# A change to a kernel

A Trainium2 kernel in raw Bass. Each change is traced through the code before it is run; then its result is given, and at the end why.

## The inputs

From the reference program:

~~~python
kernel_name = 'mk_sandwich_d2_jaxref_r4_1eff1b'
~~~

The reference program's inputs, by name, type and shape:

~~~text
L0_attn_x: float32 [8, 1024, 256]
L0_attn_Wq1: float32 [256, 256]
L0_attn_Wq2: float32 [256, 256]
L0_attn_Wk1: float32 [256, 256]
L0_attn_Wk2: float32 [256, 256]
L0_attn_Wv: float32 [256, 512]
L0_attn_Wo: float32 [512, 256]
L0_attn_lq1: float32 [16, 16]
L0_attn_lk1: float32 [16, 16]
L0_attn_lq2: float32 [16, 16]
L0_attn_lk2: float32 [16, 16]
L0_ffn_W1: float32 [1024, 256]
L0_ffn_b1: float32 [1024]
L0_ffn_W2: float32 [256, 1024]
L0_ffn_b2: float32 [256]
L1_attn_W1: float32 [256, 512]
L1_attn_b1: float32 [512]
L1_attn_W2: float32 [256, 256]
L1_attn_b2: float32 [256]
L1_attn_conv_shared_weight: float32 [16, 15]
L1_ffn_gate_w: float32 [16, 256]
L1_ffn_gate_b: float32 [16]
L1_ffn_We1: float32 [16, 256, 128]
L1_ffn_be1: float32 [16, 128]
L1_ffn_We2: float32 [16, 128, 256]
L1_ffn_be2: float32 [16, 256]
L1_ffn_We3: float32 [16, 256, 128]
L1_ffn_be3: float32 [16, 128]
L1_ffn_ws1: float32 [256, 256]
L1_ffn_bs1: float32 [256]
L1_ffn_ws2: float32 [256, 256]
L1_ffn_bs2: float32 [256]
L1_ffn_ws3: float32 [256, 256]
L1_ffn_bs3: float32 [256]
~~~

## The kernel

This version passes the check below. Parts that the changes do not touch are left out, as marked.

~~~python
import math
from contextlib import ExitStack
import concourse.bass as bass
from concourse import mybir
F32, BF16, U32, F32R = mybir.dt.float32, mybir.dt.bfloat16, mybir.dt.uint32, mybir.dt.float32r
ALU, ACT, AX = mybir.AluOpType, mybir.ActivationFunctionType, mybir.AxisListType
P = 128
B, S, E = 8, 1024, 256
H, D = 16, 16
VD = 2 * D
VC = VD
VO = VD + 1
EC = E // P
GT = 4
GN = GT * P
G = B * S // GN
GB = S // GN
SB = S // P
MATS = 4
# ... lines 20 to 23 left out
NE, NG, INTER, NSH = 16, 4, 128, 2
NX = NE + NSH
EPG = NE // NG
TT = 2 * P
EPS = 1e-5
LAM_INIT = 0.8 - 0.6 * math.exp(-0.3 * (12 - 1))
MASKED = -1e30
BIG = 1e30
class Chain:
    def __init__(self, eng, sem, per_turn=0):
        self.eng, self.sem, self.per, self.base, self.n = eng, sem, per_turn, 0, 0
    def turn(self, g):
        assert self.n in (0, self.per), (self.n, self.per)
        self.base, self.n = g * self.per, 0
    def mark(self, ins):
        ins.then_inc(self.sem, 1)
        self.n += 1
    def wait(self):
        self.eng.wait_ge(self.sem, self.base + self.n)
    def link(self, ins):
        self.mark(ins)
        self.wait()
# ... lines 46 to 69 left out
class Mem:
    def __init__(self, nc, ctx, tag):
        self.nc, self.ctx, self.tag, self.own = nc, ctx, tag, []
    def sb(self, name, shape, dt=F32):
        return self.ctx.enter_context(self.nc.sbuf_tensor(f"{self.tag}_{name}", shape, dt))
    def ps(self, name, shape=(P, 512)):
        return self.ctx.enter_context(self.nc.psum_tensor(f"{self.tag}_{name}", list(shape), F32))
    def sem(self, name):
        self.own.append(self.nc.semaphore(f"{self.tag}_{name}").__enter__())
        return self.own[-1]
# ... lines 80 to 96 left out
def bcast(ap, shape):
    return ap.to_broadcast(shape)
# ... lines 99 to 220 left out
def project(nc, I, C, x_in, parts, values):
# ... lines 222 to 224 left out
    with ExitStack() as ctx:
# ... lines 226 to 229 left out
        stats, mv, var, rstd = m.sb("stats", [P, GT, 6]), m.sb("mv", [P, GT, 2]), m.sb("var", [P, GT]), m.sb("rstd", [P, GT])
# ... lines 231 to 233 left out
        TQ = 4
# ... lines 235 to 237 left out
        tp = [m.ps(f"tp{i}") for i in range(2)]
# ... lines 239 to 268 left out
        def _(pool):
# ... lines 270 to 272 left out
                nc.gpsimd.tensor_tensor(rstd[:], var[:], C["neghalf"][:, 0:GT], ALU.pow).then_inc(rstd_ready, 1)
            def ternary(n, q):
                w, exact = (C[k][:].rearrange("p c n -> p (c n)")[:, q * TW:(q + 1) * TW] for k in (("w1t", "w1r"), ("w2t", "w2r"))[n])
                done = Chain(pool, tern_steps)
# ... lines 277 to 365 left out
        def _(pe):
            def transposes(g):
                pe.wait_ge(xn_ready, g + 1)
                if g:
                    pe.wait_ge(xl_ready, g * EC)
                for c in range(EC):
                    for t in range(GT):
                        ins = nc.tensor.transpose(tp[c][:, t * P:(t + 1) * P], xn[:, t, c * P:(c + 1) * P], C["ident"][:])
                    ins.then_inc(tp_ready, 1)
# ... lines 375 to 401 left out
def attend(nc, I, C, parts, values, heads):
    PARTS6 = [(0, 0), (0, 1), (1, 0), (1, 1), (0, 2), (2, 0)]
    KR = len(PARTS6) * D
    SL = 4
    T = B * H // 2
    HB = GN // P
# ... lines 408 to 413 stand in the diff
    NST = NGR * len(BLOCKS)
    DIAG = [g for g, (half, j, off) in enumerate(GROUPS) if j >= HB * half]
    SUMS = [HB * 2, NGR]
    ITEMS = [(a, mp, i, c) for a in range(2) for mp in range(2) for k in range(HB)
             for i, c in ((HB + k, 0), (k, 0), (HB + k, 1))]
    NI = len(ITEMS)
    NM = 4 * SB
    RING = [("max", n) for n in range(NI)]
    for before, step in ((35, ("turn", 0)), (6, ("rows", 0)), (4, ("turn", 1))):
        RING.insert(before, step)
    RING_AT = [20, 22, 22, 22, 24, 25, 25, 26, 28, 29, 30, 31, 33, 34, 34, 37, 37, 37, 39, 39, 40, 41, 42, 42, 46, 47,
# ... lines 425 to 441 stand in the diff
    with ExitStack() as ctx:
        m = Mem(nc, ctx, "att")
        ops = m.sb("ops", [KR + 3, SL, 2, MATS, S], BF16)
        va = m.sb("va", [P, SL, 2, SB, VC])
        pr = m.sb("p", [P, R, 4, GN])
        mcol = m.sb("mcol", [P, 2, 2, NM])
        mneg = m.sb("mneg", [NM, 2, P])
        mpart = m.sb("mpart", [NM, 3, P], BF16)
# ... lines 450 to 468 stand in the diff
        block = ctx.enter_context(nc.Block())
        @block.sync
# ... lines 471 to 476 stand in the diff
                sp.dma_start(va[:, s].rearrange("p a t v -> p a (t v)"), vd[t]).then_inc(loaded[s], 16)
            def place(t, s):
                sp.wait_ge(mp_ready, t + 1)
                for k in range(3):
                    for a in range(2):
# ... lines 482 to 496 stand in the diff
                    load(t + 3, (t + 3) % SL)
                if t + 1 < T:
                    place(t + 1, (t + 1) % SL)
# ... lines 500 to 509 stand in the diff
                a, mp, i, c = ITEMS[n]
                k, s = RING_NO["max", t, n], t % SL
                if k >= NB:
                    pe.wait_ge(ring_read, k - NB + 1)
                w, diag = min(GN, (i + 1) * P - c * GN), i // HB == c
                ins = nc.tensor.matmul(ring[k % NB][:, 0:w], ops[0:KR, s, a, mp, i * P:(i + 1) * P],
                                       ops[0:KR, s, a, 2 + mp, c * GN:c * GN + w], start=True, stop=not diag)
                if diag:
                    ins = nc.tensor.matmul(ring[k % NB][:, w - P:w], C["identb"][:], C["mask"][:], start=False, stop=True)
                ins.then_inc(ring_ready, 1)
            def max_rows(t):
                k = RING_NO["rows", t, 0]
                pe.wait_ge(max_joined, t + 1)
                pe.wait_ge(ring_read, k - NB + 1)
                nc.tensor.transpose(ring[k % NB][0:NM, 0:P], mcol[:, t % 2, 0], C["ident"][:]).then_inc(ring_ready, 1)
            def turn_sums(t, x):
                k = RING_NO["turn", t, x]
                pe.wait_ge(o_copied, 2 * t + x + 1)
                pe.wait_ge(ring_read, k - NB + 1)
                for b in range(HB):
                    ins = nc.tensor.transpose(ring[k % NB][:, b * P:(b + 1) * P], ot[:, x, b * P:(b + 1) * P], C["ident"][:])
                ins.then_inc(ring_ready, 1)
            def scores(t, n):
                (half, j, off), (a, mp), s = GROUPS[n // 4], BLOCKS[n % 4], t % SL
                if t * NST + n >= NS:
                    pe.wait_ge(exp_done, t * NST + n - NS + 1)
                nc.tensor.matmul(stp[(t * NST + n) % NS][:, off:GN], ops[:, s, a, 2 + mp, j * P:(j + 1) * P],
                                 ops[:, s, a, mp, half * GN + off:(half + 1) * GN], start=True, stop=True).then_inc(st_ready, 1)
            def pv(t, g):
                half, j, off = GROUPS[g]
                if j == 0 and (t or not half):
                    pe.wait_ge(o_copied, 2 * t + 1 - half)
                pe.wait_ge(exp_done, t * NST + 4 * g + 4)
                if g in DIAG:
                    pe.wait_ge(masked, t * len(DIAG) + DIAG.index(g) + 1)
                for b, (a, mp) in enumerate(BLOCKS):
                    row = b * VC
                    ins = nc.tensor.matmul(op[row:row + VC, off:GN], va[:, t % SL, a, j, :], pr[:, g % R, b, off:GN],
                                           start=(j == 0), stop=(j == HB * (half + 1) - 1), tile_position=(0, row))
                ins.then_inc(pv_done, 1)
            pe.wait_ge(loaded[0], LOADS)
# ... lines 551 to 566 stand in the diff
                            if PV_AT[g] == late * NST + n and 0 <= t - late < T:
# ... lines 568 to 574 stand in the diff
                                elif kind == "rows":
                                    max_rows(pair)
                                else:
                                    turn_sums(pair, x)
        @block.scalar
        def _(act):
            def copy_o(t, x):
                act.wait_ge(pv_done, t * NGR + SUMS[x])
# ... lines 583 to 588 stand in the diff
                    off = GROUPS[g][2]
                    if t < T:
                        if b == 0 and t * NGR + g >= R:
                            act.wait_ge(pv_done, t * NGR + g - R + 1)
                        act.wait_ge(st_ready, t * NST + n + 1)
                        act.activation(pr[:, g % R, b, off:GN], stp[(t * NST + n) % NS][:, off:GN], ACT.Exp, scale=SCALE).then_inc(exp_done, 1)
                    for x in range(2):
                        late, at_ = divmod(COPY_AT[x], NST)
                        if n == at_ and 0 <= t - late < T:
# ... lines 598 to 631 stand in the diff
                        d = pr[:, g % R, :, off:off + P]
                        pool.affine_select(out=d, in_=d, compare_op=ALU.is_ge, fill=0.0, base=0,
                                           pattern=[[0, 4], [1, P]], channel_multiplier=-1).then_inc(masked, 1)
        @block.vector
        def _(v):
            mc, nch = Chain(v, mp_steps, 3), Chain(v, norm_steps, 2)
            def reduce_item(t, n):
                a, mp, i, c = ITEMS[n]
                k, col = RING_NO["max", t, n], (2 * a + mp) * SB + i
                v.wait_ge(ring_ready, k + 1)
                v.tensor_reduce(mcol[:, t % 2, c, col:col + 1], ring[k % NB][:, 0:min(GN, (i + 1) * P - c * GN)],
                                AX.X, ALU.max).then_inc(ring_read, 1)
                if n == NI - 1:
                    join_chunks(t, k)
            def join_chunks(t, k):
                v.wait_ge(ring_read, k + 1)
                one, two = (mcol[:, t % 2, c].rearrange("p (h i) -> p h i", i=SB)[:, :, HB:SB] for c in range(2))
                v.tensor_tensor(one, one, two, ALU.max).then_inc(max_joined, 1)
            def max_parts(t):
# ... lines 651 to 655 left out
                v.tensor_scalar(mneg[:, 0], ring[k % NB][0:NM, 0:P], -1.0, None, ALU.mult).then_inc(ring_read, 1)
                v.wait_ge(ring_read, k + 1)
# ... lines 658 to 663 left out
            def norm(t, x):
# ... lines 665 to 667 left out
                if k >= 2:
                    v.wait_ge(joined, 2 * (k - 1))
                if k:
                    v.wait_ge(ring_read, RING_NO["turn", t - 1 + x, 1 - x] + 1)
                o = ring[no % NB][:].rearrange("p (b m w) -> p b m w", b=HB, m=4)
                nch.link(v.reciprocal(rl[:], o[:, :, :, VR]))
                lam = C["neglam"][:, 2 * t:2 * t + 2]
                nch.link(v.tensor_tensor(rl[:, :, 1:4:2], rl[:, :, 1:4:2], bcast(lam.unsqueeze(1), [P, HB, 2]), ALU.mult))
                v.tensor_tensor(o12[:, k % 2], o[:, :, :, 0:VR], bcast(rl[:].unsqueeze(3), [P, HB, 4, VR]), ALU.mult).then_inc(ring_read, 1)
# ... lines 677 to 685 stand in the diff
                        if kind == "max":
                            reduce_item(pair, x)
                        elif kind == "rows":
                            max_parts(pair)
                        else:
                            norm(pair, x)
class Power:
    def __init__(self, C, before):
        self.asked, self.told, self.C, self.before = C["var_ready"], C["rstd_ready"], C, before
    def request(self, ins):
        ins.then_inc(self.asked, 1)
    def receive(self, v, k):
        v.wait_ge(self.told, self.before + k + 1)
    def ask(self, v, ins, k):
        self.request(ins)
        self.receive(v, k)
    def serve(self, nc, pool, var, rstd, k):
# ... lines 703 to 711 stand in the diff
    order = [(g, c) for g in range(2) for c in range(HC)] + [(0, HC + c) for c in range(EC)]
    for g in range(G):
        order += [(g + 2, c) for c in range(HC) if g + 2 < G] + [(g + 1, HC + c) for c in range(EC) if g + 1 < G]
    before = {one: n for n, one in enumerate(order)}
    last = {}
    for n, (g, c) in enumerate(order):
        last[g, c] = max([k for k in range(n) if order[k][1] % 2 == c % 2], default=None)
    return order, before, last
def merge_and_ffn(nc, I, C, heads, x_in, x_out):
    HC = H * VD // P
# ... lines 722 to 732 stand in the diff
        yn, yb, yf, xo = m.sb("yn", [P, GT, E]), m.sb("yb", [P, GT, E]), m.sb("yf", [P, GT, E]), m.sb("xo", [P, 2, GT, E])
        stats, mv = m.sb("stats", [P, 3, GT, 6]), m.sb("mv", [P, 3, GT, 2])
# ... lines 735 to 750 stand in the diff
        block = ctx.enter_context(nc.Block())
# ... lines 752 to 758 stand in the diff
                sp.wait_ge(out_ready, g + 1)
                sp.dma_start(at(og, g), xo[:, g % 2]).then_inc(x_stored[g % 2], 16)
            for g in range(2):
# ... lines 762 to 774 stand in the diff
                if g + 4 < G:
                    sp.wait_ge(x1_ready, g + 3)
                    load_x(g + 4)
            store(G - 1)
            for r in range(2):
                sp.wait_ge(x_stored[r], 16 * G // 2)
# ... lines 781 to 791 stand in the diff
            def bank_free(g, c):
                was = last[g, c]
                if was is None:
                    return
                pe.wait_ge(tp_copied, was + 1)
                if chunks[was][1] >= HC:
# ... lines 798 to 807 stand in the diff
                if g and t % 2 == 0:
                    pe.wait_ge(ya_read, 4 * (g - 1) + 2 * (t // 2) + 2)
                for c in range(HC):
                    ins = nc.tensor.matmul(ya[t // 2][:, t % 2 * E:(t % 2 + 1) * E], mt[:, c, t * P:(t + 1) * P],
                                           C["wo"][:, c], start=(c == 0), stop=(c == HC - 1))
                ins.then_inc(ya_ready, 1)
            def turn_x(g):
                pe.wait_ge(xn_ready, g + 1)
                for c in range(EC):
                    bank_free(g, HC + c)
                    for t in range(GT):
                        ins = nc.tensor.transpose(tp[c % 2][:, t * P:(t + 1) * P], xn[:, g % 2, t, c * P:(c + 1) * P], C["ident"][:])
                    ins.then_inc(tp_ready, 1)
# ... lines 821 to 846 left out
            for g in range(G):
# ... lines 848 to 856 left out
                        turn_x(g + 1)
                for t in range(GT):
# ... lines 859 to 869 stand in the diff
            def x_group(g):
                for c in range(EC):
                    act.wait_ge(tp_ready, turned(g, HC + c))
                    act.activation(xt[:, g % 2, c].bitcast(F32R), tp[c % 2][:], ACT.Copy).then_inc(tp_copied, 1)
            def scaled(dst, src, n, t):
                return act.activation(dst, src, ACT.Identity, bias=nmr[:, n, t:t + 1], scale=rstd[:, n, t:t + 1])
            def norm_merged(g):
                act.wait_ge(ya_scale, g + 1)
                if g:
                    act.wait_ge(x1_ready, g)
                for t in range(GT):
                    scaled(yn[:, t], ya[t // 2][:, t % 2 * E:(t % 2 + 1) * E], 0, t).then_inc(ya_read, 1)
            def norm_x(g):
                act.wait_ge(x1_scale, g + 1)
                if g >= 2:
                    act.wait_ge(tp_ready, turned(g - 2, NTP - 1))
                for t in range(GT):
                    ins = scaled(xn[:, g % 2, t], x1[:, g % 3, t], 1, t)
                ins.then_inc(xn_ready, 1)
# ... lines 889 to 895 left out
            def gelu(g, n):
                act.wait_ge(hid_ready, g * FM + n + 1)
                if g:
# ... lines 899 to 916 stand in the diff
                    if ahead and n in (0, 2):
                        merged(g + 2, n)
                        merged(g + 2, n + 1)
                    gelu(g, n)
                    if n == 3 and g + 1 < G:
                        norm_x(g + 1)
                    if n == 4 and g:
# ... lines 924 to 952 stand in the diff
            def scales(n, k, ready):
                power.receive(v, k)
                v.scalar_tensor_tensor(out=nmr[:, n], in0=mv[:, n, :, 0], scalar=-1.0, in1=rstd[:, n], op0=ALU.mult, op1=ALU.mult).then_inc(ready, 1)
            def merged_stats(g):
                v.wait_ge(ya_ready, (g + 1) * GT)
                spread(0, lambda t: ya[t // 2][:, t % 2 * E:(t % 2 + 1) * E])
            def merged_add(g):
                v.wait_ge(ya_read, 4 * (g + 1))
# ... lines 961 to 963 left out
                v.tensor_tensor(x1[:, g % 3], xs[:, g % 2], yn[:], ALU.add).then_inc(x1_ready, 1)
                v.wait_ge(x1_ready, g + 1)
                spread(1, lambda t: x1[:, g % 3, t])
            def x_low(g):
                for c in range(EC):
                    v.wait_ge(tp_copied, turned(g, HC + c))
                    v.tensor_tensor(xl[:, g % 2, c].bitcast(F32R), tp[c % 2][:], xt[:, g % 2, c], ALU.subtract).then_inc(xl_ready, 1)
# ... lines 971 to 973 left out
            def finish_stats(g):
                if g:
                    v.wait_ge(yf_ready, g)
                for n in range(2):
                    v.wait_ge(yo_ready, g * GT + 2 * n + 2)
                    v.tensor_tensor(yb[:, 2 * n:2 * n + 2], yo[n][:].rearrange("p (t e) -> p t e", t=2),
                                    bcast(C["b2"][:].unsqueeze(1), [P, 2, E]), ALU.add).then_inc(yo_read, 1)
# ... lines 981 to 985 left out
                    v.wait_ge(x_stored[g % 2], 16 * (g // 2))
                v.tensor_tensor(xo[:, g % 2], x1[:, g % 3], yf[:], ALU.add).then_inc(out_ready, 1)
# ... lines 988 to 1015 stand in the diff
                    low_part(g, n)
                if g + 1 < G:
                    x_low(g + 1)
# ... lines 1019 to 1021 left out
                    finish(g - 1)
# ... lines 1023 to 1030 stand in the diff
            finish_stats(G - 1)
            scales(2, nth["c", G - 1], y_scale)
            finish(G - 1)
def convolve(nc, I, C, x_in, x_out):
# ... lines 1035 to 1040 left out
    with ExitStack() as ctx:
# ... lines 1042 to 1051 left out
        stats, mv, var, rstd = m.sb("stats", [P, SB, 6]), m.sb("mv", [P, SB, 2]), m.sb("var", [P, SB]), m.sb("rstd", [P, SB])
        tap, yo = [m.ps(f"tap{i}") for i in range(NTL)], [m.ps(f"yo{i}") for i in range(2)]
        ap, gpp = m.ps("a"), m.ps("g")
        tp = [ap, gpp]
        x_loaded, x_stored = m.sems("x_loaded", 2), m.sems("x_stored", 2)
        (edges, in_stats, tap_done, out_stats, xn_ready, tp_ready, tp_copied, a_ready, g_ready, sig_done, glu_done,
         taps_ready, taps_read, acc_ready, yo_ready, yo_read, out_ready) = (m.sem(n) for n in (
             "edges", "in_stats", "tap_done", "out_stats", "xn_ready", "tp_ready", "tp_copied", "a_ready", "g_ready", "sig_done",
             "glu_done", "taps_ready", "taps_read", "acc_ready", "yo_ready", "yo_read", "out_ready"))
        power = Power(C, 4 * G)
        xg = x_in.rearrange("(b t p) e -> b p t e", p=P, t=SB)
        og = x_out.rearrange("(b t p) e -> b p t e", p=P, t=SB)
        block = ctx.enter_context(nc.Block())
        @block.sync
        def _(sp):
# ... lines 1067 to 1077 left out
            for dst, src, sem in expert_weights(I, C):
                sp.dma_start(dst, src).then_inc(sem, 16)
            turns(sp, B, 2, body)
            for r in range(2):
                sp.wait_ge(x_stored[r], 16 * (B // 2 + 1))
# ... lines 1083 to 1091 left out
        def _(pe):
            pe.wait_ge(C["s_conv"], 64)
            pe.wait_ge(edges, 2 + EC * NT)
            def gates(b):
                pe.wait_ge(xn_ready, b + 1)
                wait_pos(pe, glu_done, b * NTL)
                wait_pos(pe, sig_done, b * NTL)
                for n, (c, h) in enumerate(TILES):
                    wait_pos(pe, tp_copied, b * NTL + n - 1)
                    for t in range(GT):
                        ins = nc.tensor.transpose(tp[n % 2][:, t * P:(t + 1) * P], xn[:, h * GT + t, c * P:(c + 1) * P], C["ident"][:])
                    ins.then_inc(tp_ready, 1)
                pe.wait_ge(tp_copied, (b + 1) * NTL)
# ... lines 1105 to 1156 left out
                    v.tensor_scalar(dg[:, c, k], C["ident"][:], C["filt"][:, c, k:k + 1], None, ALU.mult).then_inc(edges, 1)
# ... lines 1158 to 1230 left out
def experts(nc, I, C, x_in, x_out):
    NT2 = (2 * B * S + NE * (TT - 1)) // TT
    REG = B * S + TT
    DUMP = NE * REG
    LEAST = 2 * B * S // TT
    NDUMP = NT2 - LEAST
    SPARE = DUMP - LEAST * TT
    TQ = TT // P
    XB = 4
    RW = E + XB
    XN, YB = 4, 3
    W3, W2, BE2, BI = 2 * INTER, 4 * INTER, 4 * INTER + E, 4 * INTER + 2 * E
    rows = nc.dram_tensor("moe_rows", (DUMP + NDUMP * TT, RW), F32, kind="Internal").ap()
    outs = nc.dram_tensor("moe_outs", (2 * B * S + XB * TT, E), F32, kind="Internal").ap()
    with ExitStack() as ctx:
        m = Mem(nc, ctx, "moe")
        sh = m.sb("sh", [P, G, GT, E])
        work = m.sb("work", [P, 2 * GT * E + XN * 2 * GT * RW + 2 * EC * GN + 4 * GN])
# ... lines 1249 to 1261 left out
        yo, sg, hg = second.take("r t e", r=XB, t=TQ, e=E), second.take("r n", r=2, n=TT), second.take("r n", r=2, n=TT)
# ... lines 1263 to 1268 left out
        stats, mv, var, rstd = m.sb("stats", [P, GT, 6]), m.sb("mv", [P, GT, 2]), m.sb("var", [P, GT]), m.sb("rstd", [P, 2, GT])
# ... lines 1270 to 1278 left out
        pos, base = m.sb("pos", [P, GT, NE]), m.sb("base", [P, NE])
# ... lines 1280 to 1283 left out
        steps, tile_no = m.sb("steps", [P, B * S // TT]), m.sb("tile_no", [P, 1])
# ... lines 1285 to 1291 left out
        tp, rt, ct, h1, h3 = bank[0:2], bank[2], bank[3], bank[4:6], bank[6:8]
# ... lines 1293 to 1296 left out
        (consts, own_steps, scale_ready, xn_ready, tp_ready, xt_ready, lg_ready, lg_shift, exp_done, weighed, sel_ready, cum_ready, slots_ready,
         h1_ready, h3_ready, silu_done, h_done, y_ready, sh_ready, zeros_stored, tab_ready, tabt_ready, rows_ready, w13_ready,
         xgt_ready, tx_ready, hx_ready, sx_done, gx_done, yx_ready, yo_ready, ids_set, ids_ready, yn_ready, out_ready) = (m.sem(n) for n in (
            "consts", "own_steps", "scale_ready", "xn_ready", "tp_ready", "xt_ready", "lg_ready", "lg_shift", "exp_done", "weighed", "sel_ready",
            "cum_ready", "slots_ready", "h1_ready", "h3_ready", "silu_done", "h_done", "y_ready", "sh_ready", "zeros_stored",
            "tab_ready", "tabt_ready", "rows_ready", "w13_ready", "xgt_ready", "tx_ready", "hx_ready", "sx_done", "gx_done",
            "yx_ready", "yo_ready", "ids_set", "ids_ready", "yn_ready", "out_ready"))
        power = Power(C, 4 * G + 2 * B)
        xw, sw = C["xw"], C["sw"]
        NC = 13
        xg_in = x_in.rearrange("(g t p) e -> g p t e", p=P, t=GT)
        yin = outs[0:2 * B * S].rearrange("(g t p k) e -> g p t k e", p=P, t=GT, k=2)
        og = x_out.rearrange("(g t p) e -> g p t e", p=P, t=GT)
        block = ctx.enter_context(nc.Block())
        @block.sync
        def _(sp):
# ... lines 1313 to 1323 left out
            for n in range(NDUMP):
                sp.dma_start(rows[DUMP + n * TT:DUMP + (n + 1) * TT].rearrange("(p t) e -> p (t e)", t=TQ), zero[:].rearrange("p t e -> p (t e)")).then_inc(zeros_stored, 16)
            for g in range(G - 2):
                sp.wait_ge(xn_ready, 2 * g + 2)
# ... lines 1328 to 1353 left out
        def _(pool):
            pool.memset(zero[:, :, 0:E], 0.0).then_inc(consts, 1)
            pool.iota(zero[:, :, E:RW], [[1, TQ], [TT, XB]], base=2 * B * S, channel_multiplier=TQ, allow_small_or_imprecise_dtypes=True).then_inc(consts, 1)
# ... lines 1357 to 1411 left out
        def _(pe):
# ... lines 1413 to 1419 left out
                        ins = nc.tensor.transpose(tp[c][:, t * P:(t + 1) * P], xn[:, g % XN, 0, t, c * P:(c + 1) * P], C["ident"][:])
# ... lines 1421 to 1472 left out
                ins = nc.tensor.matmul(tp[0][0:1, n * P:n * P + NT2], tab[0:NT2, n:n + 1], C["ident"][0:NT2, 0:NT2], start=True, stop=True)
# ... lines 1474 to 1476 left out
            def turn(i):
# ... lines 1478 to 1482 left out
                        ins = nc.tensor.transpose(tx[i % 2][:, c * TT + t * P:c * TT + (t + 1) * P], xg[:, i % XB, t, c * P:(c + 1) * P], C["ident"][:])
# ... lines 1484 to 1516 left out
        def _(act):
# ... lines 1518 to 1528 left out
            def normal(g):
# ... lines 1530 to 1532 left out
                for k in range(2):
                    for t in range(GT):
                        ins = act.activation(xn[:, g % XN, k, t, 0:E], xs[:, g % 2, t], ACT.Identity, bias=nmr[:, g % 2, t:t + 1],
                                             scale=rstd[:, g % 2, t:t + 1])
# ... lines 1537 to 1588 left out
        def _(v):
# ... lines 1590 to 1658 left out
            def keep(g):
# ... lines 1660 to 1719 left out
            def biased(i, one):
# ... lines 1721 to 1723 left out
                v.tensor_tensor(yo[:, i % XB], yx[i % 2][:].rearrange("p (t e) -> p t e", t=TQ),
                                bcast(part_of(one, BE2, BE2 + E).unsqueeze(1), [P, TQ, E]), ALU.add).then_inc(yo_ready, 1)
# ... lines 1726 to 1762 left out
def program(nc, I, out):
    with ExitStack() as ctx:
        m = Mem(nc, ctx, "c")
        C = {
            "filt": m.sb("filt", [P, EC, K]), "neglam": m.sb("neglam", [P, B * H]),
            "ident": m.sb("ident", [P, P]), "fold": m.sb("fold", [P, 2 * VO]),
            "thr": m.sb("thr", [P, 2, 2]), "identb": m.sb("identb", [P, P], BF16), "mask": m.sb("mask", [P, P], BF16),
            "tri_g": m.sb("tri_g", [P, NG, NG]), "neghalf": m.sb("neghalf", [P, H * GT]),
            "s_qkv": m.sem("s_qkv"), "s_ffn": m.sem("s_ffn"), "s_conv": m.sem("s_conv"), "s_moe": m.sem("s_moe"), "go": m.sem("go"),
            "var_ready": m.sem("var_ready"), "rstd_ready": m.sem("rstd_ready"),
            "sw": m.sb("sw", [P, NSH, 2 * EC * INTER + E]),
            "xb1": m.sb("xb1", [P, NX]), "xb3": m.sb("xb3", [P, NX]), "bs2": m.sb("bs2", [P, E]),
            "gw": m.sb("gw", [P, EC, NE]), "gb": m.sb("gb", [P, GT, NE]),
# ... lines 1776 to 1782 stand in the diff
            ffn = Mem(nc, until_ffn, "f")
            C["wo"], C["b1"], C["b2"] = ffn.sb("wo", [P, H * VD // P, E]), ffn.sb("b1", [P, FM]), ffn.sb("b2", [P, E])
# ... lines 1785 to 1836 left out
~~~

## The check

Each version is built for the chip and then run in the instruction-level simulator with its race detector on. The run must end, and the outputs must be finite and agree with the reference within bounds. A version can fail by a data race, a semaphore race, a deadlock, NaN or inf, wrong values, a read of memory that it has not written, or a refusal by the build. The simulator fills memory that was never written with NaN and refuses most reads of bytes that still belong to an earlier tile. The race detector takes semaphore waits and drains, with what follows from them, as order. Queue order serves between TensorE's matmuls and transposes, except in the row-tile case below; on another engine it does not order a compute instruction's write after an earlier compute instruction's read, whatever the distance. It also counts as data races, when nothing orders them, two engines on one PSUM bank and 32-partition quadrant, reads included; two matmuls from different row tiles of one tiling mode into one bank and quadrant; and two Pool instructions in which different Q7 cores both read or both write the same 16 partitions, the cores being counted from each operand's start partition. A wait on an engine's compute instruction covers its earlier compute instructions. Most reads of SBUF or PSUM bytes last written under another tensor's name are refused, padding included.

## Change 1, to the kernel above

~~~diff
--- before.py
+++ after.py
@@ -408,6 +408,7 @@
     SCALE = 1.0 / math.sqrt(D)
     VR = VC - 1
     R, NB, NS = 6, 4, 3
+    FIRST_BY_SP = 3
     GROUPS = [(half, j, max(0, j - HB * half) * P) for half in (1, 0) for j in range(HB * (half + 1))]
     NGR = len(GROUPS)
     BLOCKS = [(a, mp) for a in range(2) for mp in range(2)]
@@ -425,17 +426,16 @@
                47, 47, 48, 49, 49, 50, 51, 52, 53, 53, 54, 55, 55, 57, 59, 60, 60, 60, 61, 61, 64, 65, 65, 67, 67]
     PV_AT = [10, 10, 15, 21, 27, 27, 35, 35, 38, 44, 48, 48]
     COPY_AT = [35, 48]
-    JOIN_BEFORE = {0: 0, 2: 1}
+    SCALE_AT = 2
     def ring_step(t, k):
         kind, n = RING[k]
         pair = {"max": t + 2, "rows": t + 1, "turn": t - n}[kind]
-        return (kind, pair, n) if 0 <= pair < T else None
+        return (kind, pair, n) if 0 <= pair < T and (kind, t) != ("rows", -1) else None
     RING_NO = {}
     for n in range(NI):
         RING_NO["max", 0, n] = n
-        RING_NO["max", 1, n] = NI + 1 + n
     RING_NO["rows", 0, 0] = NI
-    for t in range(T + 1):
+    for t in range(-1, T + 1):
         for k in range(len(RING)):
             if ring_step(t, k):
                 RING_NO.setdefault(ring_step(t, k), len(RING_NO))
@@ -450,19 +450,21 @@
         ot = m.sb("ot", [P, 2, GN])
         rl = m.sb("rl", [P, HB, 4])
         o12 = m.sb("o12", [P, 2, HB, 4, VR])
-        ofin = m.sb("ofin", [P, 2, 2, SB, VD])
-        osum = m.sb("osum", [P, 2, HB, VC // 2])
+        ofin = m.sb("ofin", [P, 2, SB, 2, VD])
+        od = m.sb("od", [P, 2, 2, HB, VD])
+        osum = m.sb("osum", [P, 2, 2, HB, VC // 2])
+        orms = m.sb("orms", [P, 2, HB])
         ring = [m.ps(f"ring{i}") for i in range(NB)]
         stp = [m.ps(f"st{i}") for i in range(NS)]
         op = m.ps("pv")
         loaded, max_placed, o_stored = m.sems("loaded", SL), m.sems("max_placed", SL), m.sems("o_stored", 2)
         (ones_set, ring_ready, ring_read, max_joined, mp_steps, mp_ready, st_ready, exp_done, masked, pv_done, o_copied,
-         norm_steps, joined, summed, negated, head_ready) = (m.sem(n) for n in (
+         norm_steps, joined, summed, scaled, head_ready) = (m.sem(n) for n in (
              "ones_set", "ring_ready", "ring_read", "max_joined", "mp_steps", "mp_ready", "st_ready", "exp_done", "masked",
-             "pv_done", "o_copied", "norm_steps", "joined", "summed", "negated", "head_ready"))
+             "pv_done", "o_copied", "norm_steps", "joined", "summed", "scaled", "head_ready"))
         pd = parts.rearrange("k m (t a d) n -> t k d a m n", d=D, a=2)
         vd = values.rearrange("(t a) p n -> t p a n", a=2)
-        hd = heads.rearrange("(t a) p n -> t p a n", a=2)
+        hd = heads.rearrange("(b c) p (s h n) -> b h p c s n", c=GB, s=GT, h=H // 2)
         LOADS = 16 * (2 * len(PARTS6) * 2 + 1)
         PLACED = 16 * 6
         ctx.callback(cleared, nc, m)
@@ -471,6 +473,8 @@
         def _(sp):
             def load(t, s):
                 for n, (a, b) in enumerate(PARTS6):
+                    if t == 0 and n >= FIRST_BY_SP:
+                        continue
                     for side, part in ((0, a), (2, b)):
                         for mat in range(side, side + 2):
                             sp.dma_start(ops[n * D:(n + 1) * D, s, :, mat, :], pd[t, part, :, :, mat]).then_inc(loaded[s], 16)
@@ -482,15 +486,16 @@
                         sp.dma_start(ops[KR + k:KR + k + 1, s, a, 0:2, :], mpart[a * NM // 2:(a + 1) * NM // 2, k, :]).then_inc(max_placed[s], 16)
             def store(t, q):
                 sp.wait_ge(head_ready, 2 * (t + 1))
-                sp.dma_start(hd[t], ofin[:, q].rearrange("p a b v -> p a (b v)")).then_inc(o_stored[q], 16)
+                for c in range(GB):
+                    sp.dma_start(hd[t // (H // 2), t % (H // 2), :, c], ofin[:, q, c * GT:(c + 1) * GT].rearrange("p s a v -> p s (a v)")).then_inc(o_stored[q], 16)
             later = later_weights(I, C)
             for t in range(3):
                 load(t, t)
             sp.wait_ge(ones_set, 1)
             place(0, 0)
             for t in range(T):
-                if t >= 2:
-                    store(t - 2, t % 2)
+                if t >= 3:
+                    store(t - 3, (t - 3) % 2)
                 if t + 3 < T:
                     if t:
                         sp.wait_ge(pv_done, t * NGR)
@@ -500,10 +505,10 @@
                 if t < SL:
                     for dst, src, sem in later[t::SL]:
                         sp.dma_start(dst, src).then_inc(sem, 16)
-            for t in (T - 2, T - 1):
+            for t in (T - 3, T - 2, T - 1):
                 store(t, t % 2)
             for r in range(2):
-                sp.wait_ge(o_stored[r], 16 * (T // 2))
+                sp.wait_ge(o_stored[r], 16 * GB * (T // 2))
         @block.tensor
         def _(pe):
             def max_item(t, n):
@@ -551,16 +556,13 @@
             for n in range(NI):
                 max_item(0, n)
             max_rows(0)
-            pe.wait_ge(loaded[1], LOADS)
-            for n in range(NI):
-                max_item(1, n)
-            for t in range(T + 1):
-                if t < T:
+            for t in range(-1, T + 1):
+                if 0 <= t < T:
                     pe.wait_ge(max_placed[t % SL], PLACED * (t // SL + 1))
                 if t + 2 < T:
                     pe.wait_ge(loaded[(t + 2) % SL], LOADS * ((t + 2) // SL + 1))
                 for n in range(NST):
-                    if t < T:
+                    if 0 <= t < T:
                         scores(t, n)
                     for late in (1, 0):
                         for g in range(NGR):
@@ -568,7 +570,7 @@
                                 pv(t - late, g)
                     for late in (1, 0):
                         for k in range(len(RING)):
-                            if RING_AT[k] == late * NST + n and t >= late and ring_step(t - late, k):
+                            if RING_AT[k] == late * NST + n and t >= late - 1 and ring_step(t - late, k):
                                 kind, pair, x = ring_step(t - late, k)
                                 if kind == "max":
                                     max_item(pair, x)
@@ -583,6 +585,10 @@
                 if t:
                     act.wait_ge(ring_read, RING_NO["turn", t - 1, x] + 1)
                 act.activation(ot[:, x], op[:], ACT.Copy).then_inc(o_copied, 1)
+            for n in range(FIRST_BY_SP, len(PARTS6)):
+                for side in (0, 2):
+                    for mat in range(side, side + 2):
+                        act.dma_start(ops[n * D:(n + 1) * D, 0, :, mat, :], pd[0, PARTS6[n][side // 2], :, :, mat]).then_inc(loaded[0], 16)
             for t in range(T + 1):
                 for n in range(NST):
                     g, b = n // 4, n % 4
@@ -598,34 +604,45 @@
                             copy_o(t - late, x)
         @block.gpsimd
         def _(pool):
-            def join(t, x):
+            done = Chain(pool, summed)
+            steps = Chain(pool, scaled)
+            def add_up(t, x):
+                k = 2 * t + x
+                pool.wait_ge(ring_read, RING_NO["turn", t, x] + 1)
+                both = o12[:, k % 2].rearrange("p b (a m) w -> p a b m w", a=2)
+                for a in range(2):
+                    pool.tensor_tensor(od[:, 0, a, :, 0:VR], both[:, a, :, 0], both[:, a, :, 1], ALU.add).then_inc(joined, 1)
+                pool.wait_ge(joined, 2 * k + 2)
+                done.link(pool.tensor_tensor(od[:, 1, :, :, 0:VR], od[:, 0, :, :, 0:VR], od[:, 0, :, :, 0:VR], ALU.mult))
+                done.mark(pool.tensor_copy(osum[:, :, :, :, VR // 2:], od[:, :, :, :, VR // 2:VR // 2 + 1]))
+                done.link(pool.tensor_tensor(osum[:, :, :, :, 0:VR // 2], od[:, :, :, :, 0:VR // 2], od[:, :, :, :, VR // 2 + 1:VR], ALU.add))
+                for w in (8, 4, 2, 1):
+                    done.link(pool.tensor_tensor(osum[:, :, :, :, 0:w], osum[:, :, :, :, 0:w], osum[:, :, :, :, w:2 * w], ALU.add))
+            def scale(t, x):
                 k, q, half = 2 * t + x, t % 2, 1 - x
-                pool.wait_ge(ring_read, RING_NO["turn", t, x] + 1)
                 if t >= 2:
-                    pool.wait_ge(o_stored[q], 16 * (t // 2))
-                both = o12[:, k % 2].rearrange("p b (a m) w -> p a b m w", a=2)
-                here = ofin[:, q, :, half * HB:(half + 1) * HB]
-                for a in range(2):
-                    pool.tensor_tensor(here[:, a, :, 0:VR], both[:, a, :, 0], both[:, a, :, 1], ALU.add).then_inc(joined, 1)
-                pool.wait_ge(joined, 2 * k + 2)
-                if k:
-                    pool.wait_ge(head_ready, k)
-                more = Chain(pool, summed)
-                more.base = 5 * k
-                pool.tensor_copy(osum[:, :, :, VR // 2:], here[:, :, :, VR // 2:VR // 2 + 1]).then_inc(summed, 1)
-                more.n += 1
-                more.link(pool.tensor_tensor(osum[:, :, :, 0:VR // 2], here[:, :, :, 0:VR // 2], here[:, :, :, VR // 2 + 1:VR], ALU.add))
-                for w in (8, 4, 2):
-                    more.link(pool.tensor_tensor(osum[:, :, :, 0:w], osum[:, :, :, 0:w], osum[:, :, :, w:2 * w], ALU.add))
-                pool.tensor_scalar(osum[:, :, :, 0:2], osum[:, :, :, 0:2], -1.0, None, ALU.mult).then_inc(negated, 1)
-                pool.wait_ge(negated, k + 1)
-                pool.tensor_tensor(here[:, :, :, VR:], osum[:, :, :, 0:1], osum[:, :, :, 1:2], ALU.add).then_inc(head_ready, 1)
+                    pool.wait_ge(o_stored[q], 16 * GB * (t // 2))
+                total, square = osum[:, 0, :, :, 0], osum[:, 1, :, :, 0]
+                keep = 1.0 / (1.0 - LAM_INIT) ** 2
+                steps.mark(pool.tensor_scalar(od[:, 0, :, :, VR], total, -1.0, None, ALU.mult))
+                steps.link(pool.tensor_tensor(orms[:], total, total, ALU.mult))
+                steps.link(pool.tensor_tensor(orms[:], orms[:], square, ALU.add))
+                steps.link(pool.tensor_scalar(orms[:], orms[:], keep / VD, keep * EPS, ALU.mult, ALU.add))
+                steps.link(pool.tensor_tensor(orms[:], orms[:], C["neghalf"][:, 0:2 * HB].rearrange("p (a b) -> p a b", a=2), ALU.pow))
+                pool.tensor_tensor(ofin[:, q, half * HB:(half + 1) * HB].rearrange("p b a v -> p a b v"), od[:, 0], bcast(orms[:].unsqueeze(3), [P, 2, HB, VD]),
+                                   ALU.mult).then_inc(head_ready, 1)
+                pool.wait_ge(head_ready, k + 1)
             pool.memset(ops[KR:KR + 3, :, :, 2:4, :].rearrange("p s a m n -> p (s a) (m n)"), 1.0).then_inc(ones_set, 1)
             pool.wait_ge(ones_set, 1)
-            for t in range(T + 1):
+            for t in range(T + 2):
                 for n, g in enumerate(DIAG):
-                    if t and n in JOIN_BEFORE:
-                        join(t - 1, JOIN_BEFORE[n])
+                    if n == 0 and t >= 2:
+                        add_up(t - 2, 1)
+                        scale(t - 2, 1)
+                    if n == 0 and 1 <= t <= T:
+                        add_up(t - 1, 0)
+                    if n == SCALE_AT and 1 <= t <= T:
+                        scale(t - 1, 0)
                     if t < T:
                         off = GROUPS[g][2]
                         pool.wait_ge(exp_done, t * NST + 4 * g + 4)
@@ -677,9 +694,7 @@
             for n in range(NI):
                 reduce_item(0, n)
             max_parts(0)
-            for n in range(NI):
-                reduce_item(1, n)
-            for t in range(T + 1):
+            for t in range(-1, T + 1):
                 for k in range(len(RING)):
                     if ring_step(t, k):
                         kind, pair, x = ring_step(t, k)
@@ -703,9 +718,9 @@
         pool.wait_ge(self.asked, self.before + k + 1)
         nc.gpsimd.tensor_tensor(rstd, var, self.C["neghalf"][:, 0:var.shape[1]], ALU.pow).then_inc(self.told, 1)
 def power_order():
-    order = ["h", "h", "a", "b", "h", "a", "b"]
+    order = ["a", "b", "a", "b"]
     for g in range(G):
-        order += ["c"] * (g > 0) + ["h"] * (g + 3 < G) + ["a", "b"] * (g + 2 < G)
+        order += ["c"] * (g > 0) + ["a", "b"] * (g + 2 < G)
     return order + ["c"]
 def turn_order():
     HC = H * VD // P
@@ -722,11 +737,9 @@
     NTP = HC + EC
     with ExitStack() as ctx:
         m = Mem(nc, ctx, "ffn")
-        os_ = m.sb("os", [P, 2, H, GT, VD])
+        os_ = m.sb("os", [P, 2, GT, H * VD])
         xs = m.sb("xs", [P, 2, GT, E])
-        sq = m.sb("sq", [P, H * GT, VD])
-        hv, hr = m.sb("hv", [P, H * GT]), m.sb("hr", [P, H * GT])
-        on, mt = m.sb("on", [P, GT, H * VD]), m.sb("mt", [P, HC, GN])
+        mt = m.sb("mt", [P, HC, GN])
         x1, xn = m.sb("x1", [P, 3, GT, E]), m.sb("xn", [P, 2, GT, E])
         xt, xl = m.sb("xt", [P, 2, EC, GN]), m.sb("xl", [P, 2, EC, GN])
         hf, ht, hl = m.sb("hf", [P, FM, GN]), m.sb("ht", [P, FM, GN]), m.sb("hl", [P, FM, GN])
@@ -735,16 +748,15 @@
         var, rstd, nmr = m.sb("var", [P, 3, GT]), m.sb("rstd", [P, 3, GT]), m.sb("nmr", [P, 3, GT])
         tp, hp, ya, yo = ([m.ps(f"{n}{i}") for i in range(2)] for n in ("tp", "hp", "ya", "yo"))
         h_loaded, x_loaded, x_stored = m.sems("h_loaded", 2), m.sems("x_loaded", 2), m.sems("x_stored", 2)
-        (own_steps, squared, summed, on_ready, tp_ready, tp_copied, ya_ready, ya_scale, ya_read, x1_ready, x1_scale, xn_ready,
+        (own_steps, tp_ready, tp_copied, ya_ready, ya_scale, ya_read, x1_ready, x1_scale, xn_ready,
          xl_ready, hid_ready, gelu_done, lo_ready, yo_ready, yo_read, y_scale, yf_ready, out_ready) = (m.sem(n) for n in (
-            "own_steps", "squared", "summed", "on_ready", "tp_ready", "tp_copied", "ya_ready", "ya_scale", "ya_read", "x1_ready", "x1_scale",
+            "own_steps", "tp_ready", "tp_copied", "ya_ready", "ya_scale", "ya_read", "x1_ready", "x1_scale",
             "xn_ready", "xl_ready", "hid_ready", "gelu_done", "lo_ready", "yo_ready", "yo_read", "y_scale", "yf_ready", "out_ready"))
         power = Power(C, 0)
         chunks, before, last = turn_order()
         def turned(g, c):
             return before[g, c] + 1
         w1r, w2r = C["w1r"], C["w2r"]
-        hg = heads.rearrange("(b h) p (c w) -> b c p h w", b=B, c=GB)
         xg = x_in.rearrange("(g t p) e -> g p t e", p=P, t=GT)
         og = x_out.rearrange("(g t p) e -> g p t e", p=P, t=GT)
         ctx.callback(cleared, nc, m)
@@ -752,7 +764,7 @@
         @block.sync
         def _(sp):
             def load_heads(g):
-                sp.dma_start(os_[:, g % 2].rearrange("p h t v -> p h (t v)"), hg[g // GB, g % GB]).then_inc(h_loaded[g % 2], 16)
+                sp.dma_start(os_[:, g % 2].rearrange("p t n -> p (t n)"), heads[g]).then_inc(h_loaded[g % 2], 16)
             def load_x(g):
                 sp.dma_start(xs[:, g % 2], at(xg, g)).then_inc(x_loaded[g % 2], 16)
             def store(g):
@@ -762,13 +774,13 @@
                 load_heads(g)
                 load_x(g)
             for g in range(2, 4):
-                sp.wait_ge(on_ready, g - 1)
+                sp.wait_ge(tp_ready, turned(g - 2, HC - 1))
                 load_heads(g)
                 sp.wait_ge(x1_ready, g - 1)
                 load_x(g)
             for g in range(G):
                 if g + 4 < G:
-                    sp.wait_ge(on_ready, g + 3)
+                    sp.wait_ge(tp_ready, turned(g + 2, HC - 1))
                     load_heads(g + 4)
                 if g:
                     store(g - 1)
@@ -781,11 +793,8 @@
         @block.gpsimd
         def _(pool):
             for k, work in enumerate(power_order()):
-                if work == "h":
-                    power.serve(nc, pool, hv[:], hr[:], k)
-                else:
-                    n = "abc".index(work)
-                    power.serve(nc, pool, var[:, n], rstd[:, n], k)
+                n = "abc".index(work)
+                power.serve(nc, pool, var[:, n], rstd[:, n], k)
         @block.tensor
         def _(pe):
             pe.wait_ge(C["s_ffn"], 48)
@@ -798,10 +807,10 @@
                     pe.wait_ge(xl_ready, chunks[was][0] * EC + chunks[was][1] - HC + 1)
             def turn_heads(g, c):
                 if c == 0:
-                    pe.wait_ge(on_ready, g + 1)
+                    pe.wait_ge(h_loaded[g % 2], 16 * (g // 2 + 1))
                 bank_free(g, c)
                 for t in range(GT):
-                    ins = nc.tensor.transpose(tp[c % 2][:, t * P:(t + 1) * P], on[:, t, c * P:(c + 1) * P], C["ident"][:])
+                    ins = nc.tensor.transpose(tp[c % 2][:, t * P:(t + 1) * P], os_[:, g % 2, t, c * P:(c + 1) * P], C["ident"][:])
                 ins.then_inc(tp_ready, 1)
             def merge(g, t):
                 pe.wait_ge(tp_copied, turned(g, HC - 1))
@@ -859,11 +868,6 @@
                     down(g, t)
         @block.scalar
         def _(act):
-            def square(g):
-                act.wait_ge(h_loaded[g % 2], 16 * (g // 2 + 1))
-                if g:
-                    act.wait_ge(summed, g)
-                act.activation(sq[:], os_[:, g % 2].rearrange("p h t v -> p (h t) v"), ACT.Square).then_inc(squared, 1)
             def merged(g, c):
                 act.wait_ge(tp_ready, turned(g, c))
                 act.activation(mt[:, c], tp[c % 2][:], ACT.Copy).then_inc(tp_copied, 1)
@@ -899,18 +903,14 @@
                     act.wait_ge(lo_ready, (g - 1) * FM + n + 1)
                 act.activation(hf[:, n], hp[n % 2][:], ACT.Gelu, bias=C["b1"][:, n:n + 1])
                 act.activation(ht[:, n].bitcast(F32R), hp[n % 2][:], ACT.Gelu, bias=C["b1"][:, n:n + 1]).then_inc(gelu_done, 1)
-            square(0)
             for c in range(HC):
                 merged(0, c)
-            square(1)
+            for c in range(HC):
+                merged(1, c)
             norm_merged(0)
             norm_x(0)
-            for c in range(HC):
-                merged(1, c)
-            square(2)
+            x_group(0)
             norm_merged(1)
-            x_group(0)
-            square(3)
             for g in range(G):
                 ahead = g + 2 < G
                 for n in range(FM):
@@ -924,29 +924,12 @@
                         norm_out(g - 1)
                     if n == 4 and g + 1 < G:
                         x_group(g + 1)
-                if g + 4 < G:
-                    square(g + 4)
                 if ahead:
                     norm_merged(g + 2)
             norm_out(G - 1)
         @block.vector
         def _(v):
             own = Chain(v, own_steps)
-            def head_sum(g):
-                v.wait_ge(squared, g + 1)
-                v.tensor_reduce(hv[:], sq[:], AX.X, ALU.add).then_inc(summed, 1)
-                v.wait_ge(summed, g + 1)
-                power.request(v.tensor_scalar(hv[:], hv[:], 1.0 / VD, EPS, ALU.mult, ALU.add))
-            def head_norm(g, k):
-                power.receive(v, k)
-                own.link(v.tensor_scalar(hr[:], hr[:], 1.0 - LAM_INIT, None, ALU.mult))
-                if g:
-                    v.wait_ge(tp_ready, turned(g - 1, HC - 1))
-                dst = on[:].rearrange("p t (h v) -> p h t v", h=H)
-                hrv = hr[:].rearrange("p (h t) -> p h t", h=H)
-                for t in range(GT):
-                    ins = v.tensor_tensor(dst[:, :, t], os_[:, g % 2, :, t], bcast(hrv[:, :, t:t + 1], [P, H, VD]), ALU.mult)
-                ins.then_inc(on_ready, 1)
             def spread(n, src):
                 mean_var(v, own, C["go"], src, stats[:, n], mv[:, n], GT)
                 power.request(v.tensor_scalar(var[:, n], mv[:, n, :, 1], EPS, None, ALU.add))
@@ -988,28 +971,20 @@
             nth = {}
             for k, work in enumerate(power_order()):
                 nth[work, power_order()[:k].count(work)] = k
-            head_sum(0)
-            head_norm(0, nth["h", 0])
-            head_sum(1)
             merged_stats(0)
-            head_norm(1, nth["h", 1])
             scales(0, nth["a", 0], ya_scale)
             merged_add(0)
             scales(1, nth["b", 0], x1_scale)
-            head_sum(2)
             merged_stats(1)
-            head_norm(2, nth["h", 2])
             scales(0, nth["a", 1], ya_scale)
+            x_low(0)
             merged_add(1)
-            x_low(0)
             for g in range(G):
                 ahead = g + 2 < G
                 if g + 1 < G:
                     scales(1, nth["b", g + 1], x1_scale)
                 if g:
                     finish_stats(g - 1)
-                if g + 3 < G:
-                    head_sum(g + 3)
                 if g:
                     scales(2, nth["c", g - 1], y_scale)
                 for n in range(5):
@@ -1023,8 +998,6 @@
                 low_part(g, 7)
                 if ahead:
                     merged_stats(g + 2)
-                if g + 3 < G:
-                    head_norm(g + 3, nth["h", g + 3])
                 if ahead:
                     scales(0, nth["a", g + 2], ya_scale)
                     merged_add(g + 2)
@@ -1776,7 +1749,7 @@
         }
         parts = nc.dram_tensor("parts", (3, MATS, B * E, S), BF16, kind="Internal").ap()
         values = nc.dram_tensor("values", (B * H, P, SB * VC), F32, kind="Internal").ap()
-        heads = nc.dram_tensor("heads", (B * H, P, SB * VD), F32, kind="Internal").ap()
+        heads = nc.dram_tensor("heads", (B * GB, P, GT * H * VD), F32, kind="Internal").ap()
         x2 = nc.dram_tensor("x2", (B * S, E), F32, kind="Internal").ap()
         x3 = nc.dram_tensor("x3", (B * S, E), F32, kind="Internal").ap()
         with ExitStack() as until_ffn:
~~~

### Trace

1. The hunks, in order.
 - `attend` constants: `FIRST_BY_SP = 3`, `SCALE_AT = 2`. `ring_step` bars ("rows", -1), and `RING_NO` is filled from t = -1.
 - Buffers: `ofin` becomes [P,2,SB,2,VD]; `od` and `orms` are new; `osum` doubles. `negated` becomes `scaled`, and `hd` has a new layout.
 - SP: half of pair 0's part loads go to ACT. Each store is now GB DMAs and runs at lag 3. The final stores and waits change.
 - PE and DVE: the pair-1 maxima move into turn -1.
 - Pool: `join` becomes `add_up` plus `scale`, with the head RMS norm included, over T+2 turns.
 - `power_order`: every "h" goes.
 - `merge_and_ffn`: `os_` is reshaped; `sq`, `hv`, `hr`, `on` and their semaphores go; PE transposes `os_` directly. ACT and DVE startup are reordered.
 - `program`: `heads` becomes (B*GB, P, GT*H*VD).

2. Ring numbering. HB = 4, SB = 8, NI = 48, NGR = 12, NST = 48 and RING has 51 entries. At t = -1, max gives pair 1, rows is barred and turn gives a negative pair. So pair 1's items get numbers 49 to 96, the old `NI + 1 + n`. On PE, t = -1 issues the entries with `RING_AT` < 48. Turn 0 with late = 1 passes `t >= late - 1` and issues the others at n = 0..19. The first late = 0 entry is at n = 20, so order holds. DVE walks the same sequence. `max_rows(1)` is at turn 0, n = 26, after those items. At t = T only ("turn", 1) for pair 63 remains. Closed.

3. Loads of pair 0. SP issues 3*4 parts plus `va`, which is 13 DMAs, and ACT issues 3*4 = 12. The total is 25*16 = 400 = LOADS. `PARTS6[n][side // 2]` gives a for side 0 and b for side 2. The slot is reloaded by `load(4, 0)` only after `pv_done` 12. The full count is awaited, as the Trainium skill's DMA page requires. Closed.

4. `add_up` and `scale` on Pool. The calls run k = 0 at t = 1; k = 1, 2 at t = 2; up to k = 125, 126 at t = 64 and k = 127 at t = 65. `joined` rises by 2 per k, matching `2 * k + 2` and DVE's `2 * (k - 1)`. The chain ops on `od`, `osum` and `orms` are each waited for. The two marked ops that are not waited for at once write bytes that their successors do not touch, and the following link covers them. The final multiply is closed by `pool.wait_ge(head_ready, k + 1)` before `od` is rewritten.
 Unwritten bytes: `od[:, 1, ..., 31]` is never written, but the reads stop at VR = 31. `od[:, 0, ..., 31]` is written by the marked tensor_scalar before the multiply.
 Values: the folds 8, 4, 2, 1 sum 16 partials to column 0, and the last element is -total. The mean square is (square + total²)/32, and `keep` turns the power into (1 - LAM_INIT)*rstd. Closed.

5. Could the [P,2,2,4,w] operands be refused? They have four free dims, but the outer three merge into 16 with one step (32 in `od`, 16 in `osum`). Whether the builder merges them is not shown, so this remains a small risk.

6. Stores. Each store adds 16*GB = 32, and `scale` waits for 32*(t//2). SP stores pairs 0 to 60 in the loop, then 61, 62 and 63. `scale(63, 0)` needs o_stored[1] >= 992, which is the 31 odd pairs through 61. `store(61)` needs head_ready 124, reached at Pool turn 63. Mid-run, `scale(t, 0)` in turn t+1 needs `store(t - 2)`. SP issues that in its turn t+1, after `place(t + 1)`, which does not depend on this `scale`. No cycle. The layout `(s h n)` with n = 64 = (a v) places head 2h+a at column (2h+a)*32, the order that `wo` had. Closed.

7. `merge_and_ffn` loads. `load_heads(g)` overwrites slot g%2 after `turned(g - 2, HC - 1)`, the last transpose reading it. `turn_heads` waits for `h_loaded`. Closed.

8. ACT startup. `merged(1, c)` now precedes `norm_merged(0)`. Could it overwrite `mt` while `merge(0, t)` reads it? Its only wait is `tp_ready` for (1, c). The Trainium skill says matmuls complete in program order, so this is safe if PE issues `merge(0)` before those transposes. PE's startup lines are left out, so this stays open. In the version that passes, ACT copied group 1 only after group 0's merge was done. With two banks, chunk (1, 2) could therefore not have been issued before `merge(0)` without hanging, which makes the safe order likely.

9. `x_group(0)` now comes before `norm_merged(1)`. The transposes (0, HC+c) precede (2, c) in `turn_order`, and `merge(2)`, the first merge needing group 1's `ya_read`, waits for (2, 3). So `turn_x(0)` cannot depend on `norm_merged(1)`. Closed.

10. Power requests inside `merge_and_ffn`. DVE asks a0, b0, a1, b1, then in turn 0 a2, b2, in turn 1 c0, a3, b3, and at the end c15. The new `power_order` has the same sequence. Its length is 4 + 14*2 + 15 + 1 = 48 = 3*G. The old one had 16 each of h, a, b and c, which is 64 = 4*G.

11. Who else counts these? `Power` uses `C["var_ready"]` and `C["rstd_ready"]`, made in `program` by `m.sem` of the "c" Mem, not among the stage's own semaphores. Later stages continue the count: `power = Power(C, 4 * G)` in `convolve` and `Power(C, 4 * G + 2 * B)` in `experts`. The old total of exactly 4*G confirms that the offset is what the ffn leaves. The diff has no hunk between the ffn and `program`, so both offsets stay.

12. Values in `convolve`. On entry var_ready = rstd_ready = 48. Pool's first serve waits for `self.before + k + 1` = 65. DVE's first request raises var_ready to 49, and its first receive waits for rstd_ready >= 65, which stands at 48 and is raised only by Pool's serve. Even if DVE issued all 2*B = 16 requests of the stage without receiving, var_ready would reach 64, one short. So Pool never passes 65, rstd_ready stays at 48, and DVE never gets its scales. PE then waits on `xn_ready`, and SP on the output. This is a hang on every schedule.

13. Weighing. The attention rewrite and the ffn's own counts close. The `mt` order and the four-dim operands are possible but unproven faults that would be met earlier. The stale `4 * G` offset is certain: the run should reach `convolve` and stop there, with Pool waiting for a var_ready of 65 that cannot come.

Verdict before the run: it deadlocks (chance of passing: 3 in 100).

### Result

The version deadlocked.

~~~text
DeadlockException: Deadlock detected!
simulate(): machine quiescent with 65 timeline(s) still parked — deadlock:
  core 0 I-51563: parked on SemWait { wait: SyncWait { sync_type: semaphore, id: 214, ant_name: Some("cnv_out_ready"), wait_mode: sem_ge_imm, wait_value: Some(1), wait_reg: None }, receive_overhead_ns: 0 }
  core 0 I-51614: parked on SemWait { wait: SyncWait { sync_type: semaphore, id: 105, ant_name: Some("c_var_ready"), wait_mode: sem_ge_imm, wait_value: Some(65), wait_reg: None }, receive_overhead_ns: 35 }
  core 0 I-51665: parked on SemWait { wait: SyncWait { sync_type: semaphore, id: 202, ant_name: Some("cnv_xn_ready"), wait_mode: sem_ge_imm, wait_value: Some(1), wait_reg: None }, receive_overhead_ns: 29 }
[cut]
~~~

## Trying a fix

Steps 10 to 12 found this fault. Pool is parked on `c_var_ready` at 65, which is `self.before + k + 1` with `before` = 4 * G = 64, while the new `power_order` leaves 3 * G = 48. `cnv_xn_ready` and `cnv_out_ready` at 1 wait behind it. `experts` carries the same stale 4 * G.

~~~diff
--- before.py
+++ after.py
@@ -1032,5 +1032,5 @@
              "edges", "in_stats", "tap_done", "out_stats", "xn_ready", "tp_ready", "tp_copied", "a_ready", "g_ready", "sig_done",
              "glu_done", "taps_ready", "taps_read", "acc_ready", "yo_ready", "yo_read", "out_ready"))
-        power = Power(C, 4 * G)
+        power = Power(C, 3 * G)
         xg = x_in.rearrange("(b t p) e -> b p t e", p=P, t=SB)
         og = x_out.rearrange("(b t p) e -> b p t e", p=P, t=SB)
@@ -1275,5 +1275,5 @@
             "tab_ready", "tabt_ready", "rows_ready", "w13_ready", "xgt_ready", "tx_ready", "hx_ready", "sx_done", "gx_done",
             "yx_ready", "yo_ready", "ids_set", "ids_ready", "yn_ready", "out_ready"))
-        power = Power(C, 4 * G + 2 * B)
+        power = Power(C, 3 * G + 2 * B)
         xw, sw = C["xw"], C["sw"]
         NC = 13
~~~

With 3 * G the first serve in `convolve` waits for 49, which the first request supplies, and `experts` starts at 48 + 16 = 64. Both offsets fall by the 16 removed "h" requests. The run had already reached `convolve`, so the attention and ffn waits end and the builder took the wide operands. What remains is wrong values or a race in what had not yet run; the trace makes both unlikely. Chance of passing: 88 in 100.

The patched version passed the check.

The two runs bear out that the offset in `convolve` was stale, and by the recount the one in `experts` was stale too. The simulator finds no further fault; the patched version was not run on a chip. The patch cures the fault: each `Power` starts from the count that the earlier stages leave, and no wait or work is added or given up. The two hunks ran only together, so the one in `experts` was not tested alone. No other place to mend shows in the printed lines.

## Why change 1 failed

`var_ready` and `rstd_ready` are made once in `program` and keep their counts from stage to stage, so each `Power` must start from the number of requests already made. Before the change the removed "h" entries made the merge stage's total exactly `4 * G`, and that equality protected the literal offsets. A chip would hang too: by the code no increment remains, and the Trainium skill's page on debugging hangs names unsatisfiable semaphore waits as a cause.

The trace in hindsight. The verdict was right. Step 11 decided it, by finding `Power(C, 4 * G)` still in place after step 10 had recounted the requests; both steps hold, and step 12 gave the exact wait that the message prints. Step 8 rested on left-out tensor-engine lines, and its argument reaches only chunk (1, 2), leaving (1, 0) and (1, 1) unproven. Step 9 also leaned on the unseen issue order, and step 12 took the 2*B requests from the offset in `experts`. Step 5's doubt about four free dims is settled by the failing run, which was built and simulated. Step 8's doubt about `mt` is settled for the simulator by the patched version, which keeps that order and passed.

To carry over. When a change adds or removes requests on a semaphore pair whose count runs on through later stages, recount the total and compare it with every later starting offset, here each `Power(C, ...)`, even in stages the diff does not touch.
